# A change to a kernel

A Trainium2 kernel in raw Bass for eight cores. Each change is traced through the code before it is run; then its result is given, and at the end why.

## The inputs

From the reference program:

~~~python
kernel_name = 'mk_seq_preln_d1_jaxref_1024_e22fb6'
def setup_inputs(seed: int = 0):
    np.random.seed(seed)
    _w = jnp.asarray
    def _L0_attn_setup():
        import jax, jax.numpy as jnp
        import numpy as np
        import math
        D_MODEL, HEADS, KQ = (1024, 16, 64)
        B, S = (4, 2048)
        key = jax.random.key(seed)
        k0, k1, k2, k3, k4 = jax.random.split(key, 5)
        scale = D_MODEL ** (-0.5)
        return {'x_BSE': jax.random.normal(k0, (B, S, D_MODEL), dtype=jnp.float32), 'w_q': jax.random.normal(k1, (D_MODEL, HEADS, KQ), dtype=jnp.float32) * scale, 'w_k': jax.random.normal(k2, (D_MODEL, HEADS, KQ), dtype=jnp.float32) * scale, 'w_v': jax.random.normal(k3, (D_MODEL, HEADS, KQ), dtype=jnp.float32) * scale, 'w_o': jax.random.normal(k4, (D_MODEL, HEADS, KQ), dtype=jnp.float32) * scale}
    _L0_attn_in = _L0_attn_setup()
    def _L0_ffn_setup():
        import jax, jax.numpy as jnp
        import numpy as np
        N_HEADS = 4
        RAILS = 64
        RAIL_W = 16
        MULT = 4
        N_EMBD = RAILS * RAIL_W
        B, T = (4, 2048)
        key = jax.random.key(seed)
        k1, k2, k3, k4 = jax.random.split(key, 4)
        x = jax.random.normal(k1, (B, T, N_EMBD), dtype=jnp.float32)
        rail_maker = jax.random.normal(k2, (N_HEADS, RAILS, RAIL_W, RAIL_W), dtype=jnp.float32) * 0.02
        rail_up_proj = jax.random.normal(k3, (N_HEADS, RAILS, RAIL_W * MULT, RAIL_W), dtype=jnp.float32) * 0.02
        w_cproj = jax.random.normal(k4, (N_EMBD, N_EMBD * MULT * N_HEADS), dtype=jnp.float32) * 0.02
        return {'x': x, 'rail_maker': rail_maker, 'rail_up_proj': rail_up_proj, 'w_cproj': w_cproj}
    _L0_ffn_in = _L0_ffn_setup()
    _d = {
        "L0_attn_x_BSE": _L0_attn_in["x_BSE"],
        "L0_attn_w_q": _L0_attn_in["w_q"],
        "L0_attn_w_k": _L0_attn_in["w_k"],
        "L0_attn_w_v": _L0_attn_in["w_v"],
        "L0_attn_w_o": _L0_attn_in["w_o"],
        "L0_ffn_rail_maker": _L0_ffn_in["rail_maker"],
        "L0_ffn_rail_up_proj": _L0_ffn_in["rail_up_proj"],
        "L0_ffn_w_cproj": _L0_ffn_in["w_cproj"],
    }
    _x0 = _d["L0_attn_x_BSE"]
    _d["L0_attn_x_BSE"] = jax.random.normal(jax.random.fold_in(jax.random.key(seed), 1), (16, 2048, 1024), dtype=_x0.dtype)
    del _x0
    return _d
~~~

## The kernel

This version passes the check below. Parts that the changes do not touch are left out, as marked.

~~~python
import numpy as np
import ml_dtypes
import concourse.bass as bass
import concourse.mybir as mybir
from concourse.bass_utils import run_bass_kernel_spmd
F32 = mybir.dt.float32
BF16 = mybir.dt.bfloat16
AF = mybir.ActivationFunctionType
ALU = mybir.AluOpType
AX = mybir.AxisListType
S = 2048
E = 1024
NCH = 8
NPAIR = 8
MSHIFT = 60.0
STEPS = [(b, kt) for b in range(4) for kt in range(4 * b + 4)]
NST = len(STEPS)
NIT = NPAIR * NST
DIAG = [i for i, (b, kt) in enumerate(STEPS) if kt >= 4 * b]
BLOCK_END = {i: b for i, (b, kt) in enumerate(STEPS) if kt == 4 * b + 3}
NU = 64
UNITS = [(0, 0), (0, 1), (1, 0), (1, 1), (0, 2), (0, 3), (1, 2), (1, 3)]
UNITS += [(g, tt) for g in range(2, 16) for tt in range(4)]
FIRST = {g: UNITS.index((g, 0)) for g in range(16)}
LAST = {UNITS.index((g, 3)): g for g in range(16)}
SB = 16512
O_X = 0
O_R = (65536, 98304)
O_SL = (131072, 147456)
O_P = 163840
O_DN = 172032
O_W = 180224
O_STG = 188416
O_XC = 196608
O_MEAN = 204800
O_RS = 206848
O_CONST = 208896
UNIT_MM = {"K": 8, "Q": 8, "V": 32, "NK": 4, "NQ": 4, "NX": 1, "BC": 2, "RL": 16, "M": 8, "E": 8, "O": 8}
UNIT_COST = {"K": 4, "Q": 4, "V": 1.3, "NK": 2, "NQ": 2, "NX": 1, "BC": 1, "RL": 1, "M": 4, "E": 4, "O": 4}
def pair_units(s, p):
    names = ["K0", "Q0", "K1", "Q1", "K2", "Q2", "K3", "Q3", "V0", "NK0", "NQ0", "V1", "NX0", "V2", "V3", "BC0"]
    return [(nm[:-1], s, p, int(nm[-1])) for nm in names]
def plan(s):
    if s == 0:
        before = []
        names = ["K0", "Q0", "V0", "K1", "Q1", "K2", "Q2", "K3", "Q3", "NK0", "NQ0", "NX0"]
        for nm in names:
            before.append((nm[:-1], s, 0, int(nm[-1])))
        before.append(("BC", s, 0, 0))
    else:
        before = pair_units(s, 0)
    by_step = []
    for p in range(NPAIR - 1):
        us = pair_units(s, p + 1)
        if s == 0 and p == 0:
            us = [("V", 0, 0, i) for i in range(1, 4)] + us + [("RL", 0, 0, i) for i in range(8)]
        items = [(u, j) for u in us for j in range(UNIT_MM[u[0]])]
        total = sum(UNIT_COST[u[0]] for u, j in items)
        width = [512 - 128 * max(0, kt - 4 * b) for b, kt in STEPS]
        chunks = [[] for _ in STEPS]
        done, t, upto = 0.0, 0, width[0] / sum(width)
        for u, j in items:
            while done / total >= upto and t < NST - 1 and (j == 0 or u[0] not in ("NK", "NQ")):
                t += 1
                upto += width[t] / sum(width)
            chunks[t].append((u, j))
            done += UNIT_COST[u[0]]
        by_step += chunks
    own = [[] for _ in STEPS]
    for i in range(64):
        own[12 + i * 12 // 64].append((("O", s, 0, i // 8), i % 8))
        own[24 + i * 8 // 64].append((("O", s, 1, i // 8), i % 8))
    for i in range(32):
        own[32 + i * 8 // 32].append((("O", s, 2, i // 8), i % 8))
    own[35] += [(("M", s, 1, 0), j) for j in range(8)]
    own[38] += [(("E", s, 1, 0), j) for j in range(8)]
    by_step += own
    behind = [("O", s, 2, ec) for ec in range(4, 8)] + [("O", s, 3, ec) for ec in range(4)]
    behind += [("M", s, 1, 1)] + [("O", s, 3, ec) for ec in range(4, 8)] + [("E", s, 1, 1)]
    return before, by_step, behind
SUMS_BEFORE = {
    ("K", 0): [(k, sp, h) for sp in range(2) for h in range(2) for k in "ME"],
    ("Q", 0): [("M", 2, 0), ("E", 2, 0), ("M", 2, 1), ("E", 2, 1), ("M", 3, 0)],
    ("V", 0): [("E", 3, 0), ("M", 3, 1), ("E", 3, 1)],
}
PLAN = [plan(0), plan(1)]
UID = {}
for _s in range(2):
    _b, _st, _h = PLAN[_s]
    for _u in _b:
        UID[_u] = len(UID)
    for _c in _st:
        for _u, _j in _c:
            if _j == 0:
                UID[_u] = len(UID)
    for _u in _h:
        UID[_u] = len(UID)
NF = len(UID)
def ln_index(s, second, sp):
    return 4 * (2 * s + second) + sp - 4
FF_NORMS = [
    {0: (0, 1, 2), 2: (0, 1, 3), 8: (1, 0, 0), 14: (1, 0, 1), 20: (1, 0, 2), 26: (1, 0, 3)},
    {0: (1, 1, 2), 2: (1, 1, 3)},
]
LN_ORDER = [(s, second, sp) for s in range(2) for second in range(2) for sp in range(4)][4:]
LI = {}
for _s in range(2):
    for _k in sorted(FF_NORMS[_s]):
        LI[FF_NORMS[_s][_k]] = len(LI)
def build_program():
    nc = bass.Bass("TRN2", target_bir_lowering=False)
    xt = nc.dram_tensor("xt", [2, E, S], F32, kind="ExternalInput").ap()
    wqkv = nc.dram_tensor("wqkv", [NPAIR, 3, 128, 1024], F32, kind="ExternalInput").ap()
    wo = nc.dram_tensor("wo", [128, 8192], F32, kind="ExternalInput").ap()
    wcp = nc.dram_tensor("wcp", [16, 128, 8192], F32, kind="ExternalInput").ap()
    mkT = nc.dram_tensor("mkT", [128, 1024], F32, kind="ExternalInput").ap()
    upT = nc.dram_tensor("upT", [128, 4096], F32, kind="ExternalInput").ap()
    y = nc.dram_tensor("y", [2, E, S], F32, kind="ExternalOutput").ap()
    wcpb = nc.dram_tensor("wcpb", [16, 128, 8192], BF16, kind="Internal").ap()
    wob = nc.dram_tensor("wob", [128, 8192], BF16, kind="Internal").ap()
    railsd = nc.dram_tensor("railsd", [128, 4096], BF16, kind="Internal").ap()
# ... lines 122 to 141 left out
    def sb(name, shape, dt, off):
        return nc.alloc_sbuf_tensor_at(name, shape, dt, offset=SB + off)
    xbuf = sb("xbuf", [128, 16384], F32, O_X)
    lnt = [sb("ln1_0", [128, 16384], BF16, O_R[0]), sb("ln1_1", [128, 16384], BF16, O_R[1])]
# ... lines 146 to 155 left out
    ks = [sb("ks%d" % i, [128, 2048], BF16, O_SL[i] + 4096) for i in range(2)]
    vs = [sb("vs%d" % i, [128, 4096], BF16, O_SL[i] + 8192) for i in range(2)]
    wot = [sb("wot%d" % i, [128, 8192], BF16, O_SL[i]) for i in range(2)]
    wff = [sb("wff%d" % i, [128, 8192], BF16, O_SL[i]) for i in range(2)]
# ... lines 160 to 166 left out
    sq = {"K": sb("sqk", [128, 2048], BF16, O_XC), "Q": sb("sqq", [128, 2048], BF16, O_XC + 4096)}
# ... lines 168 to 186 left out
    psS = nc.alloc_psum_tensor("psS", [128, 2048], F32)
    psA = nc.alloc_psum_tensor("psA", [128, 1024], F32)
    psF = nc.alloc_psum_tensor("psF", [128, 1024], F32)
    def fbank(uid):
        return psF[:, 512 * (uid % 2):512 * (uid % 2) + 512]
    def cbank(n):
        b = n % 3
        return psF[:, 0:512] if b == 2 else psA[:, 512 * b:512 * b + 512]
    lbank = psF[:, 512:1024]
    from contextlib import ExitStack
    stack = ExitStack()
    def sem(name):
        return stack.enter_context(nc.semaphore(name))
# ... lines 200 to 208 left out
    w_in = {"K": sem("wk_in"), "Q": sem("wq_in"), "V": sem("wv_in")}
# ... lines 210 to 227 left out
    d_rc = sem("d_rc")
    avt_ev = sem("avt_ev")
# ... lines 230 to 252 left out
    c_add = sem("c_add")
    def slot(s, p):
        return (s + p) % 2
    def wff_of(s, g):
        return wff[(slot(s, 7) + g) % 2]
    def ends(chunk):
        return [u for u, j in chunk if j == UNIT_MM[u[0]] - 1]
    def ln_src(key, c):
        s, second, sp = key
        if s == 1 and not second:
            return stg[c % 4][:]
        return xbuf[:, c * 2048 + sp * 512:c * 2048 + sp * 512 + 512]
    def ln_dst(key, c):
        s, second, sp = key
        t = ln2[s] if second else lnt[s]
        return t[:, c * 2048 + sp * 512:c * 2048 + sp * 512 + 512]
    def diag_index(T):
        return (T // NST) * len(DIAG) + DIAG.index(T % NST)
    def width(it):
        b, kt = STEPS[it % NST]
        return 512 - 128 * max(0, kt - 4 * b)
    def block_index(s, it):
        if 0 <= it < NIT and it % NST in BLOCK_END:
            return (s * NPAIR + it // NST) * 4 + BLOCK_END[it % NST]
        return None
    NV = 6
    def n_mean_bank(sp):
        return psS[:, 512 * sp:512 * sp + 512]
    def n_sqr_bank(sp):
        return psA[:, 512 * (sp % 2):512 * (sp % 2) + 512]
    def wait_unit_out(eng, u):
        eng.wait_ge(f_out[UID[u] % 2], UID[u] // 2 + 1)
    def wait_unit_mm(eng, u):
        eng.wait_ge(f_mm, UID[u] + 1)
    def wait_mean_mm(eng, key):
        if ("M",) + key in UID:
            wait_unit_mm(eng, ("M",) + key)
        else:
            eng.wait_ge(l_mm, 2 * LI[key] + 1)
    def wait_square_mm(eng, key):
        if ("E",) + key in UID:
            wait_unit_mm(eng, ("E",) + key)
        else:
            eng.wait_ge(l_mm, 2 * LI[key] + 2)
    def wait_var(eng, key):
        if ("E",) + key in UID:
            wait_unit_out(eng, ("E",) + key)
        else:
            eng.wait_ge(l_var, LI[key] + 1)
    def tensor(pe):
        def unit(u, j):
            kind, s, p, i = u
            uid = UID[u]
            ps = fbank(uid)
            n = s * NPAIR + p
            end = j == UNIT_MM[kind] - 1
            if j == 0:
# ... lines 310 to 319 left out
            if kind in ("K", "Q"):
                w = wk if kind == "K" else wq
                mm = pe.matmul(ps, w[:, 128 * j:128 * j + 128],
                               lnt[s][:, j * 2048 + i * 512:j * 2048 + i * 512 + 512],
                               start=(j == 0), stop=end)
            elif kind == "V":
                tt, c = divmod(j, 8)
                tok = c * 2048 + i * 512 + tt * 128
                mm = pe.matmul(ps[:, 128 * tt:128 * tt + 128], lnt[s][:, tok:tok + 128],
                               wv[:, 128 * c:128 * c + 128], start=(c == 0), stop=(c == 7))
            elif kind in ("NK", "NQ"):
                if j == 0:
                    pe.wait_ge(sq_ev, 8 * n + 7 + (kind == "NQ"))
                mm = pe.matmul(ps[32 * j:32 * j + 32, :], ind[:], sq[kind[1]][:, 512 * j:512 * j + 512],
                               start=True, stop=True, tile_position=(0, 32 * j))
            elif kind == "NX":
                pe.wait_ge(sp_ev, 2 * n + 2)
                mm = pe.matmul(ps[0:2, 0:8], grp[:, 4:6], spread[:], start=True, stop=True)
            elif kind == "BC":
                if j == 0:
                    pe.wait_ge(bd_ev, n + 1)
                mm = pe.matmul(ps[:, 4 * j:4 * j + 4], sel[:, 128 * j:128 * j + 128], bd[:, 0:4],
                               start=True, stop=True)
            elif kind == "RL":
# ... lines 344 to 346 left out
                G = 4 * i + g
                mm = pe.matmul(ps[32 * t:32 * t + 32, 128 * g:128 * g + 128],
                               mkb[32 * t:32 * t + 32, 32 * G:32 * G + 32],
                               upb[32 * t:32 * t + 32, 128 * G:128 * G + 128],
                               start=True, stop=True, tile_position=(32 * t, 32 * t))
            elif kind == "O":
                if i == 0 and j == 0:
                    pe.wait_ge(wo_in, 16 * (s + 1))
                    pe.wait_ge(avt_ev, (s * NPAIR + 7) * 4 + p + 1)
                mm = pe.matmul(ps, wot[1 - slot(s, 7)][:, 1024 * j + 128 * i:1024 * j + 128 * i + 128],
                               avt[s][:, j * 2048 + p * 512:j * 2048 + p * 512 + 512],
                               start=(j == 0), stop=end)
            else:
# ... lines 360 to 362 left out
                else:
                    pe.wait_ge(ln_sq, 8 * k + j + 1)
                mm = pe.matmul(ps, onesm[:], xc[:, 512 * j:512 * j + 512], start=(j == 0), stop=end)
            if end:
                mm.then_inc(f_mm, 1)
        def scores(s, it):
            p, t = divmod(it, NST)
            b, kt = STEPS[t]
            T = s * NIT + it
            w = width(it)
            sl = slot(s, p)
            if t == 0:
                wait_unit_out(pe, ("K", s, p, 3))
                wait_unit_out(pe, ("Q", s, p, 3))
            if it >= 2:
                pe.wait_ge(p_exp, T - 1)
            elif it == 0 and s == 1:
                pe.wait_ge(gelu, 2 * NU)
            for hh in range(2):
                mm = pe.matmul(
                    psS[:, (T % 2) * 1024 + 512 * hh + 512 - w:(T % 2) * 1024 + 512 * hh + 512],
                    ks[sl][64 * hh:64 * hh + 64, 128 * kt:128 * kt + 128],
                    qs[sl][64 * hh:64 * hh + 64, 512 * b + 512 - w:512 * b + 512],
                    start=True, stop=True)
            mm.then_inc(sc_mm, 1)
        def values(s, it):
            p, t = divmod(it, NST)
            b, kt = STEPS[t]
            T = s * NIT + it
            w = width(it)
            bi = (s * NPAIR + p) * 4 + b
            sl = slot(s, p)
            if s == 0 and p == 0:
                if kt == 4 * b:
                    wait_unit_out(pe, ("V", s, p, b))
            elif t == 0:
                wait_unit_out(pe, ("V", s, p, 3))
                wait_unit_out(pe, ("V", s, p, 2))
            if it == 0:
                pe.wait_ge(ones_set, 2 * (s + 1))
            if kt == 0 and bi > 0:
                pe.wait_ge(d_cp, bi)
                pe.wait_ge(n_cp, bi)
            if kt >= 4 * b:
                pe.wait_ge(p_mask, diag_index(T) + 1)
            elif it >= NIT - 2:
                pe.wait_ge(p_exp, T + 1)
            for hh in range(2):
                mm = pe.matmul(
                    psA[:, 512 * hh + 512 - w:512 * hh + 512],
                    vs[sl][:, 256 * kt + 128 * hh:256 * kt + 128 * hh + 128],
                    pt[T % 4][:, 512 * hh + 512 - w:512 * hh + 512],
                    start=(kt == 0), stop=(kt == 4 * b + 3))
            if kt == 4 * b + 3:
                mm.then_inc(av_blk, 1)
        def rail(s, u, h):
            g, tt = UNITS[u]
            G = 2 * g + h
            c = G % 8
            qn = (s * NU + u) * 2 + h
            if qn > s * 2 * NU:
                pe.wait_ge(gelu, qn)
            else:
                pe.wait_ge(p_exp, (s + 1) * NIT)
# ... lines 427 to 435 left out
        def norm_sum(key, square):
            k = ln_index(*key)
            if square:
                pe.wait_ge(l_mean, LI[key] + 1)
            elif LI[key] > 0:
                pe.wait_ge(l_var, LI[key])
            for c in range(NCH):
                pe.wait_ge(ln_sq if square else ln_cast, 8 * k + c + 1)
                mm = pe.matmul(lbank, onesm[:], xc[:, 512 * c:512 * c + 512],
                               start=(c == 0), stop=(c == 7))
            mm.then_inc(l_mm, 1)
# ... lines 447 to 464 left out
        for s in range(2):
            before, by_step, behind = PLAN[s]
            if s == 1:
                pe.wait_ge(c_add, NU * NCH)
# ... lines 469 to 477 left out
            for it in range(NIT + 2):
                if it < NIT:
                    scores(s, it)
                    for u, j in by_step[it]:
                        unit(u, j)
                if it >= 3 and STEPS[(it - 3) % NST][1] == 0:
                    values(s, it - 3)
                if it >= 2 and STEPS[(it - 2) % NST][1] != 0:
                    values(s, it - 2)
            for u in behind:
# ... lines 488 to 491 left out
                for j in range(UNIT_MM[u[0]]):
                    unit(u, j)
            pe.wait_ge(d_cp, (s + 1) * NPAIR * 4)
            pe.wait_ge(n_cp, (s + 1) * NPAIR * 4)
            for u in range(NU):
                g, tt = UNITS[u]
                if u == FIRST[g]:
                    pe.wait_ge(wff_in[(slot(s, 7) + g) % 2], 16 * (8 * s + g // 2 + 1))
                for ec in range(NCH):
                    if ec == 0 and u - 1 in FF_NORMS[s]:
# ... lines 502 to 522 left out
    def scalar(act):
        def cast(key, c):
            s, second, sp = key
            k = ln_index(*key)
            if c == 0:
                if k > 0:
                    wait_square_mm(act, LN_ORDER[k - 1])
                if second:
                    wait_unit_out(act, ("O", s, sp, 7))
                    wait_unit_out(act, ("O", s, sp, 6))
                elif s == 0:
                    act.wait_ge(x_in[sp], 32)
            act.copy(xc[:, 512 * c:512 * c + 512], ln_src(key, c)).then_inc(ln_cast, 1)
        def mean_out(key, ps, out):
            k = ln_index(*key)
            wait_mean_mm(act, key)
            if k > 0:
                act.wait_ge(ln_done, 8 * k)
            act.copy(mean[:], ps)
            act.activation(rs[:], ps, AF.Square).then_inc(out, 1)
        def rstd(key):
            k = ln_index(*key)
            wait_var(act, key)
            act.activation(rs[:], rs[:], AF.Ln, bias=crow[:, 0:1]).then_inc(ln_log, 1)
            act.wait_ge(ln_log, k + 1)
            act.activation(rs[:], rs[:], AF.Exp, scale=-0.5).then_inc(ln_rs, 1)
        def unit(u):
            kind, s, p, i = u
            uid = UID[u]
            if kind == "K":
                wait_unit_mm(act, u)
                act.copy(ks[slot(s, p)][:, 512 * i:512 * i + 512], fbank(uid)).then_inc(f_out[uid % 2], 1)
            elif kind == "M":
                mean_out((s, p, i), fbank(uid), f_out[uid % 2])
        def bound(s, p):
            n = s * NPAIR + p
            act.wait_ge(pr_ev, n + 1)
            act.activation(lpr[:], pr[:], AF.Ln).then_inc(lpr_ev, 1)
            act.wait_ge(lpr_ev, n + 1)
            act.activation(bd[:], lpr[:], AF.Exp, scale=0.5).then_inc(bd_ev, 1)
        def exps(s, it):
            p, t = divmod(it, NST)
            b, kt = STEPS[t]
            T = s * NIT + it
            w = width(it)
            n = s * NPAIR + p
            if t == 0:
                wait_unit_out(act, ("BC", s, p, 0))
            act.wait_ge(sc_mm, T + 1)
            for hh in range(2):
# ... lines 573 to 577 left out
        def den_out(bi):
            act.wait_ge(av_blk, bi + 1)
            if bi >= 2:
                act.wait_ge(avt_ev, bi - 1)
            act.copy(dt_[bi % 2][0:64, :], psA[64:128, 0:512])
            act.copy(dt_[bi % 2][64:128, :], psA[0:64, 512:1024]).then_inc(d_cp, 1)
        def gelus(s, u, h):
            qn = (s * NU + u) * 2 + h
            act.wait_ge(r_mm, qn + 1)
            if u == 1 and h == 0:
                act.wait_ge(avt_ev, (s + 1) * NPAIR * 4)
            act.activation(hT[u % 2][:, 2048 * h:2048 * h + 2048], psS[:], AF.Gelu).then_inc(gelu, 1)
        def first_squares(sp, h):
            act.wait_ge(x_in[2 * sp + h], 16)
            if sp >= 2 and h == 0:
                act.wait_ge(n_sqr, sp - 1)
            for c in range(4 * h, 4 * h + 4):
                xs = xbuf[:, c * 2048 + sp * 512:c * 2048 + sp * 512 + 512]
                act.activation(nsq[sp % 2][:, 512 * c:512 * c + 512], xs, AF.Square).then_inc(n_sq, 1)
        def first_mean(sp):
            act.wait_ge(n_mean, sp + 1)
            if sp >= 2:
                act.wait_ge(n_mul, NV * (sp - 1))
                act.wait_ge(n_mulg, (NCH - NV) * (sp - 1))
            act.activation(nrs[sp % 2][:], n_mean_bank(sp), AF.Square).then_inc(n_msq, 1)
        def first_rstd(sp):
            act.wait_ge(n_var, sp + 1)
            act.activation(nrs[sp % 2][:], nrs[sp % 2][:], AF.Ln, bias=crow[:, 0:1]).then_inc(n_log, 1)
            act.wait_ge(n_log, sp + 1)
            act.activation(nrs[sp % 2][:], nrs[sp % 2][:], AF.Exp, scale=-0.5).then_inc(n_rs, 1)
        def first_q_out(i):
            u = ("Q", 0, 0, i)
            wait_unit_mm(act, u)
            act.copy(qs[slot(0, 0)][:, 512 * i:512 * i + 512], fbank(UID[u])).then_inc(f_out[UID[u] % 2], 1)
        def first_v_out():
            u = ("V", 0, 0, 0)
            wait_unit_mm(act, u)
            vv = vs[slot(0, 0)][:, 0:1024].rearrange("p (t c) -> p t c", c=256)
            pv = fbank(UID[u]).rearrange("p (t c) -> p t c", c=128)
            act.copy(vv[:, :, 0:64], pv[:, :, 0:64])
            act.copy(vv[:, :, 192:256], pv[:, :, 64:128]).then_inc(f_out[UID[u] % 2], 1)
        act.wait_ge(crow_set, 1)
        act.copy(crow[:, 1:2], crow[:, 0:1])
# ... lines 621 to 623 left out
            first_mean(sp)
            first_rstd(sp)
        unit(("K", 0, 0, 0))
        first_squares(2, 0)
        first_squares(2, 1)
        first_mean(2)
        first_rstd(2)
        first_squares(3, 0)
        first_q_out(0)
        first_squares(3, 1)
        first_mean(3)
        first_rstd(3)
        first_v_out()
        for i in range(1, 4):
            unit(("K", 0, 0, i))
            first_q_out(i)
        for s in range(2):
            before, by_step, behind = PLAN[s]
            for u in before:
                if u[0] == "BC":
                    bound(s, 0)
                if s == 1:
                    unit(u)
            for it in range(NIT + 2):
                p, t = divmod(it, NST)
                if it < NIT:
                    exps(s, it)
                    if p == 7 and 26 <= t < 34:
                        cast((s, 1, 0), t - 26)
                    for u in ends(by_step[it]):
                        unit(u)
                    if p < 7 and (("V", s, p + 1, 3), 0) in by_step[it]:
                        bound(s, p + 1)
                    if p == 7 and t == 39:
                        rstd((s, 1, 0))
                bi = block_index(s, it - 2)
                if bi is not None:
                    den_out(bi)
            for c in range(NCH):
                cast((s, 1, 1), c)
            for u in behind:
                unit(u)
            gelus(s, 0, 0)
            gelus(s, 0, 1)
            rstd((s, 1, 1))
            for u in range(NU):
                if u - 1 in FF_NORMS[s]:
                    mean_out(FF_NORMS[s][u - 1], lbank, l_mean)
                if u in FF_NORMS[s] and FF_NORMS[s][u][1] == 1:
                    for c in range(NCH):
                        cast(FF_NORMS[s][u], c)
                if u + 1 < NU:
                    gelus(s, u + 1, 0)
                    gelus(s, u + 1, 1)
                if u - 1 in FF_NORMS[s]:
                    rstd(FF_NORMS[s][u - 1])
    def vector(dve):
        def squares(key):
            k = ln_index(*key)
            wait_mean_mm(dve, key)
            for c in range(NCH):
                dve.tensor_mul(xc[:, 512 * c:512 * c + 512], xc[:, 512 * c:512 * c + 512],
                               xc[:, 512 * c:512 * c + 512]).then_inc(ln_sq, 1)
        def variance(key, ps, out):
            wait_square_mm(dve, key)
            if ("M",) + key in UID:
                wait_unit_out(dve, ("M",) + key)
            else:
                dve.wait_ge(l_mean, LI[key] + 1)
            dve.tensor_tensor(rs[:], ps, rs[:], ALU.subtract).then_inc(out, 1)
        def normed(key, c0, n):
            s, second, sp = key
            k = ln_index(*key)
            if c0 == 0:
                dve.wait_ge(ln_rs, k + 1)
            lag = min(2, n - 1)
            for i in range(n + lag):
                c = c0 + i
                if i < n:
                    if s == 1 and not second:
                        m = 16 * sp + 8 + c
                        dve.wait_ge(st_in[m % 4], 16 * (m // 4 + 1))
                    if 8 * k + c >= 4:
                        dve.wait_ge(ln_done, 8 * k + c - 3)
                    dve.tensor_tensor(stg[c % 4][:], ln_src(key, c), mean[:], ALU.subtract).then_inc(ln_sub, 1)
                c -= lag
                if c >= c0:
                    dve.wait_ge(ln_sub, 8 * k + c + 1)
                    dve.tensor_tensor(ln_dst(key, c), stg[c % 4][:], rs[:], ALU.mult).then_inc(ln_done, 1)
        def unit(u):
            kind, s, p, i = u
            uid = UID[u]
            ps = fbank(uid)
            out = f_out[uid % 2]
            n = s * NPAIR + p
            if kind == "Q":
                wait_unit_mm(dve, u)
                dve.tensor_copy(qs[slot(s, p)][:, 512 * i:512 * i + 512], ps).then_inc(out, 1)
            elif kind == "V":
                wait_unit_mm(dve, u)
                vv = vs[slot(s, p)][:, 1024 * i:1024 * i + 1024].rearrange("p (t c) -> p t c", c=256)
                pv = ps.rearrange("p (t c) -> p t c", c=128)
                dve.tensor_copy(vv[:, :, 0:64], pv[:, :, 0:64])
                dve.tensor_copy(vv[:, :, 192:256], pv[:, :, 64:128]).then_inc(out, 1)
            elif kind in ("NK", "NQ"):
                q = kind == "NQ"
                wait_unit_mm(dve, u)
                dve.reduce_max(gmx[:, q:q + 1], ps, axis=AX.X).then_inc(out, 1)
                if n > 0:
                    wait_unit_mm(dve, ("NX", (n - 1) // NPAIR, (n - 1) % NPAIR, 0))
                wait_unit_out(dve, u)
                dve.tensor_scalar(spread[:, 4 * q:4 * q + 4], grp[:, 0:4], gmx[:, q:q + 1], None,
                                  ALU.mult).then_inc(sp_ev, 1)
            elif kind == "NX":
                wait_unit_mm(dve, u)
                dve.tensor_copy(nmx[:], ps[0:2, 0:8]).then_inc(out, 1)
                wait_unit_out(dve, u)
                dve.reduce_max(kmx[:], nmx[:, 0:4], axis=AX.X).then_inc(km_ev, 1)
                dve.wait_ge(km_ev, n + 1)
                dve.tensor_scalar(pr[:], nmx[:, 4:8], kmx[:, 0:1], 1e-18,
                                  ALU.mult, ALU.max).then_inc(pr_ev, 1)
            elif kind == "BC":
                wait_unit_mm(dve, u)
                dve.tensor_scalar(bias[n % 2][:], ps[:, 0:8], -0.125, MSHIFT,
                                  ALU.mult, ALU.add).then_inc(out, 1)
            elif kind == "RL":
                wait_unit_mm(dve, u)
                dve.tensor_copy(railt[:, 512 * i:512 * i + 512], ps).then_inc(out, 1)
            elif kind == "O":
                wait_unit_mm(dve, u)
                if i == 0:
                    dve.wait_ge(x_in[2 * p], 16 * (s + 1))
                    dve.wait_ge(x_in[2 * p + 1], 16 * (s + 1))
                xx = xbuf[:, i * 2048 + p * 512:i * 2048 + p * 512 + 512]
                dve.tensor_add(xx, xx, ps).then_inc(out, 1)
            elif kind == "M":
                squares((s, p, i))
            elif kind == "E":
                variance((s, p, i), ps, out)
        def mask(s, it):
            T = s * NIT + it
            w = width(it)
            dve.wait_ge(p_exp, T + 1)
            pv = pt[T % 4].ap().rearrange("p (h q) -> p h q", h=2)[:, :, 512 - w:640 - w]
            dve.tensor_tensor(pv, pv, mask2.ap().rearrange("p (h q) -> p h q", h=2),
                              ALU.mult).then_inc(p_mask, 1)
        def num_out(bi):
            dve.wait_ge(av_blk, bi + 1)
            if bi >= 2:
                dve.wait_ge(avt_ev, bi - 1)
            dve.tensor_copy(nt[bi % 2][0:64, :], psA[0:64, 0:512])
            dve.tensor_copy(nt[bi % 2][64:128, :], psA[64:128, 512:1024]).then_inc(n_cp, 1)
        def den_reciprocal(bi, r):
            if r == 0:
                dve.wait_ge(d_cp, bi + 1)
            dve.reciprocal(dt_[bi % 2][:, 128 * r:128 * r + 128],
                           dt_[bi % 2][:, 128 * r:128 * r + 128]).then_inc(d_rc, 1)
# ... lines 781 to 787 left out
            dve.wait_ge(n_sqr, sp + 1)
            dve.tensor_tensor(nrs[sp % 2][:], n_sqr_bank(sp), nrs[sp % 2][:], ALU.subtract).then_inc(n_var, 1)
            for i in range(NCH):
                c = (i + NV) % NCH
                dve.tensor_tensor(nst[c][:], xbuf[:, c * 2048 + sp * 512:c * 2048 + sp * 512 + 512],
                                  n_mean_bank(sp), ALU.subtract).then_inc(n_sub, 1)
            dve.wait_ge(n_rs, sp + 1)
            for c in range(NV):
                if c % 3 == 0:
                    dve.wait_ge(n_sub, NCH * sp + NCH - NV + c + 3)
                dve.tensor_tensor(lnt[0][:, c * 2048 + sp * 512:c * 2048 + sp * 512 + 512], nst[c][:],
                                  nrs[sp % 2][:], ALU.mult).then_inc(n_mul, 1)
        dve.memset(crow[:, 0:1], 1e-5).then_inc(crow_set, 1)
        dve.memset(onesf[:], 1.0 / 1024.0).then_inc(onesf_set, 1)
        dve.wait_ge(consts_in, 80)
        for sp in range(4):
            first_norm(sp)
        for s in range(2):
            before, by_step, behind = PLAN[s]
            for u in before:
                if s == 1 or u[0] not in ("Q", "V"):
                    unit(u)
            for it in range(NIT + 2):
                if it >= 1 and (it - 1) % NST in DIAG and it - 1 < NIT:
                    mask(s, it - 1)
                if it < NIT:
                    for u in ends(by_step[it]):
                        unit(u)
                bi = block_index(s, it - 2)
                if bi is not None:
                    num_out(bi)
                for r in range(4):
                    bi = block_index(s, it - 3 - r)
                    if bi is not None:
                        den_reciprocal(bi, r)
            for j, u in enumerate(behind):
                if j < 4:
                    den_reciprocal((s + 1) * NPAIR * 4 - 1, j)
                unit(u)
                if 4 <= j < 8:
                    normed((s, 1, 0), 2 * j - 8, 2)
            for u in range(NU):
                for ec in range(NCH):
                    n = (s * NU + u) * NCH + ec
                    g, tt = UNITS[u]
                    xx = xbuf[:, ec * 2048 + tt * 512:ec * 2048 + tt * 512 + 512]
                    dve.wait_ge(c_mm, n + 1)
                    dve.tensor_add(xx, xx, cbank(u * NCH + ec)).then_inc(c_add, 1)
                    if u == 0:
                        normed((s, 1, 1), ec, 1)
                    if ec == 0 and u - 1 in FF_NORMS[s]:
                        squares(FF_NORMS[s][u - 1])
                    if ec == 5 and u - 1 in FF_NORMS[s]:
                        variance(FF_NORMS[s][u - 1], lbank, l_var)
                    if u - 2 in FF_NORMS[s]:
                        normed(FF_NORMS[s][u - 2], ec, 1)
    def gpsimd(gp):
        def w_load(kind, n):
            i = ("K", "Q", "V").index(kind)
            gp.dma_start((wk, wq, wv)[i][:], wqkv[n % NPAIR, i]).then_inc(w_in[kind], 16)
        def square(u):
            kind, s, p, i = u
            n = s * NPAIR + p
            wait_unit_out(gp, u)
            if i == 0 and n > 0:
                wait_unit_mm(gp, ("N" + kind, (n - 1) // NPAIR, (n - 1) % NPAIR, 0))
            src = (ks if kind == "K" else qs)[slot(s, p)][:, 512 * i:512 * i + 512]
            gp.tensor_tensor(sq[kind][:, 512 * i:512 * i + 512], src, src, ALU.mult).then_inc(sq_ev, 1)
        def unit(u):
            kind, s, p, i = u
            if kind in ("K", "Q"):
                square(u)
            if kind in ("K", "Q", "V") and i == 3 and p < 7:
                wait_unit_mm(gp, u)
                w_load(kind, s * NPAIR + p + 1)
        def product(s, bi):
            gp.wait_ge(d_rc, 4 * bi + 4)
            gp.wait_ge(n_cp, bi + 1)
            p, b = divmod(bi - s * NPAIR * 4, 4)
            if s == 0 and p == 3 and b == 0:
                gp.wait_ge(rail_st, 16)
            gp.tensor_tensor(avt[s][:, p * 2048 + b * 512:p * 2048 + b * 512 + 512],
                             nt[bi % 2][:], dt_[bi % 2][:], ALU.mult).then_inc(avt_ev, 1)
        def staged_casts(key):
            k = ln_index(*key)
            wait_square_mm(gp, LN_ORDER[k - 1])
            for c in range(NCH):
                m = 16 * key[2] + c
                gp.wait_ge(st_in[m % 4], 16 * (m // 4 + 1))
                gp.tensor_copy(xc[:, 512 * c:512 * c + 512], stg[c % 4][:]).then_inc(ln_cast, 1)
        def first_products(sp):
            gp.wait_ge(n_rs, sp + 1)
            gp.wait_ge(n_sub, NCH * sp + NCH - NV)
            for c in range(NV, NCH):
                gp.tensor_tensor(lnt[0][:, c * 2048 + sp * 512:c * 2048 + sp * 512 + 512], nst[c][:],
                                 nrs[sp % 2][:], ALU.mult).then_inc(n_mulg, 1)
        gp.wait_ge(x_in[1], 16)
        for kind in ("K", "Q", "V"):
            w_load(kind, 0)
        for s in range(2):
            before, by_step, behind = PLAN[s]
            for i in range(2):
                vv = vs[i].ap().rearrange("p (t c) -> p t c", c=256)
                gp.memset(vv[:, :, 64:192], 1.0).then_inc(ones_set, 1)
            if s == 0:
                first_products(0)
                first_products(1)
            for u in before:
                if s == 0 and (u[0], u[3]) == ("Q", 0):
                    first_products(2)
                if s == 0 and (u[0], u[3]) == ("K", 1):
                    first_products(3)
                unit(u)
            if s == 0:
                gp.dma_start(mkb[:], mkT).then_inc(mkup_in, 16)
                gp.dma_start(upb[:], upT).then_inc(mkup_in, 16)
            for it in range(NIT):
                p, t = divmod(it, NST)
                for u in ends(by_step[it]):
                    unit(u)
                if s == 0 and t in (6, 26):
                    i = 2 * p + (t == 26)
                    if i >= 4:
                        gp.wait_ge(wcp_st[i % 4], 16 * (i // 4))
                    gp.dma_start(wcpb[i], wcp[i]).then_inc(wcp_st[i % 4], 16)
                if s == 0 and p == 0 and t == 16:
                    gp.dma_start(wob, wo).then_inc(wob_st, 16)
                bi = block_index(s, it - 6)
                if bi is not None:
                    product(s, bi)
            product(s, (s + 1) * NPAIR * 4 - 1)
            if s == 0:
                for u in range(NU):
                    if u in FF_NORMS[s] and FF_NORMS[s][u][1] == 0:
                        staged_casts(FF_NORMS[s][u])
                gp.wait_ge(r_mm, 2 * NU)
                for kind in ("K", "Q", "V"):
                    w_load(kind, NPAIR)
                gp.wait_ge(c_mm, NU * NCH)
    def sync(sy):
        for dst, src in [(onesm, h_onesm), (mask2, h_mask), (ind, h_ind), (sel, h_sel), (grp, h_grp)]:
            sy.dma_start(dst[:], src.ap()).then_inc(consts_in, 16)
        def x_load(s, sp):
            xv = xbuf.ap().rearrange("p (c t) -> p c t", t=2048)
            xr = xt[s].rearrange("(c p) t -> p c t", p=128)
            for h in range(2):
                sy.dma_start(xv[:, 4 * h:4 * h + 4, 512 * sp:512 * sp + 512],
                             xr[:, 4 * h:4 * h + 4, 512 * sp:512 * sp + 512]).then_inc(x_in[2 * sp + h], 16)
        def stage(key, second_time, c):
            sp = key[2]
            k = ln_index(*key)
            m = 16 * sp + 8 * second_time + c
            if second_time:
                if c < 4:
                    sy.wait_ge(ln_cast, 8 * k + c + 5)
                else:
                    sy.wait_ge(ln_done, 8 * k + c - 3)
            elif c < 4:
                sy.wait_ge(ln_done, 8 * (k - 1) + c + 5)
            else:
                sy.wait_ge(ln_cast, 8 * k + c - 3)
            sy.dma_start(stg[m % 4][:], xt[1, 128 * c:128 * c + 128, 512 * sp:512 * sp + 512]
                         ).then_inc(st_in[m % 4], 16)
        def wff_load(s, g):
            sy.wait_ge(wcp_st[g % 4], 16 * (g // 4 + 1))
            sy.dma_start(wff_of(s, g)[:], wcpb[g]).then_inc(wff_in[(slot(s, 7) + g) % 2], 16)
        for sp in range(4):
            x_load(0, sp)
        for s in range(2):
            before, by_step, behind = PLAN[s]
            if s == 0:
                wait_unit_out(sy, ("RL", 0, 0, 6))
                wait_unit_out(sy, ("RL", 0, 0, 7))
                sy.dma_start(railsd, railt[:]).then_inc(rail_st, 16)
                sy.wait_ge(rail_st, 16)
            wait_unit_mm(sy, ("BC", s, 7, 0))
            sy.dma_start(rails[:], railsd).then_inc(rail_ld, 16)
            sy.wait_ge(av_blk, (s * NPAIR + 7) * 4)
            sy.wait_ge(wob_st, 16)
            sy.dma_start(wot[1 - slot(s, 7)][:], wob).then_inc(wo_in, 16)
            sy.wait_ge(av_blk, (s + 1) * NPAIR * 4)
            wff_load(s, 0)
            wait_unit_mm(sy, ("O", s, 3, 7))
            wff_load(s, 1)
            for u in range(NU):
                g, tt = UNITS[u]
                if u - 1 in LAST and LAST[u - 1] < 14:
                    sy.wait_ge(c_mm, (s * NU + u) * NCH)
                    wff_load(s, LAST[u - 1] + 2)
                if u in FF_NORMS[s] and FF_NORMS[s][u][1] == 0:
                    for c in range(8):
                        stage(FF_NORMS[s][u], 0, c)
                if u - 1 in FF_NORMS[s] and FF_NORMS[s][u - 1][1] == 0:
                    for c in range(8):
                        stage(FF_NORMS[s][u - 1], 1, c)
                if g == 15:
                    for ec in range(NCH):
                        sy.wait_ge(c_add, (s * NU + u) * NCH + ec + 1)
                        sy.dma_start(y[s, 128 * ec:128 * ec + 128, 512 * tt:512 * tt + 512],
                                     xbuf[:, ec * 2048 + tt * 512:ec * 2048 + tt * 512 + 512]
                                     ).then_inc(y_out[tt], 16)
                    if s == 0 and tt > 0:
                        sy.wait_ge(y_out[tt - 1], 128)
                        x_load(1, tt - 1)
            if s == 0:
                sy.wait_ge(y_out[3], 128)
                x_load(1, 3)
        for tt in range(4):
            sy.wait_ge(y_out[tt], 256)
    block = stack.enter_context(nc.Block())
    block.tensor(tensor)
# ... lines 999 to 1002 left out
    stack.close()
    return nc
_NC_CACHE = {}
def _get_nc():
    if "nc" not in _NC_CACHE:
        _NC_CACHE["nc"] = build_program()
    return _NC_CACHE["nc"]
def _host_layouts(w_q, w_k, w_v, w_o, rail_maker, rail_up_proj, w_cproj):
    def by_pair(w):
        w = np.asarray(w, dtype=np.float32).reshape(8, 128, 8, 128)
        return w.transpose(2, 1, 0, 3).reshape(NPAIR, 128, 1024)
    wqkv_h = np.ascontiguousarray(np.stack([by_pair(w_k), by_pair(w_q), by_pair(w_v)], axis=1))
    woT = np.asarray(w_o, dtype=np.float32).reshape(E, E).T
# ... lines 1016 to 1023 left out
    for G in range(32):
        h4, g8 = divmod(G, 8)
        for t in range(4):
# ... lines 1027 to 1031 left out
            upT_h[32 * t + 16:32 * t + 32, 128 * G + 64:128 * G + 128] = up[h4, r1].T
    return wqkv_h, wo_h, wcp_h, mkT_h, upT_h
def kernel(L0_attn_x_BSE, L0_attn_w_q, L0_attn_w_k, L0_attn_w_v, L0_attn_w_o,
           L0_ffn_rail_maker, L0_ffn_rail_up_proj, L0_ffn_w_cproj):
# ... lines 1036 to 1042 left out
    for c in range(8):
        in_maps.append({
            "xt": np.ascontiguousarray(xt_full[2 * c:2 * c + 2]),
            "wqkv": wqkv_h, "wo": wo_h, "wcp": wcp_h, "mkT": mkT_h, "upT": upT_h,
# ... lines 1047 to 1049 left out
    out = np.concatenate(shards, axis=0)
    return np.ascontiguousarray(out.transpose(0, 2, 1)).astype(np.float32)
~~~

## The check

Each version is built for the chip and then run in the instruction-level simulator with its race detector on. The run must end, and the outputs must be finite and agree with the reference within bounds. A version can fail by a data race, a semaphore race, a deadlock, NaN or inf, wrong values, a read of memory that it has not written, or a refusal by the build. The simulator fills memory that was never written with NaN and refuses most reads of bytes that still belong to an earlier tile.

## Change 1, to the kernel above

~~~diff
--- before.py
+++ after.py
@@ -36,9 +36,11 @@
 O_RS = 206848
 O_CONST = 208896
 UNIT_MM = {"K": 8, "Q": 8, "V": 32, "NK": 4, "NQ": 4, "NX": 1, "BC": 2, "RL": 16, "M": 8, "E": 8, "O": 8}
-UNIT_COST = {"K": 4, "Q": 4, "V": 1.3, "NK": 2, "NQ": 2, "NX": 1, "BC": 1, "RL": 1, "M": 4, "E": 4, "O": 4}
+UNIT_COST = {"K": 4, "Q": 4, "V": 1.3, "NK": 3, "NQ": 3, "NX": 8, "BC": 4, "RL": 1, "M": 4, "E": 4, "O": 4}
 def pair_units(s, p):
-    names = ["K0", "Q0", "K1", "Q1", "K2", "Q2", "K3", "Q3", "V0", "NK0", "NQ0", "V1", "NX0", "V2", "V3", "BC0"]
+    names = ["K0", "Q0", "K1", "Q1", "K2", "Q2", "K3", "Q3", "NK0", "V0", "NQ0", "V1", "NX0", "V2", "V3", "BC0"]
+    if p == NPAIR - 1:
+        names = ["K0", "Q0", "K1", "Q1", "K2", "Q2", "K3", "Q3", "NK0", "NQ0", "NX0", "V0", "BC0"]
     return [(nm[:-1], s, p, int(nm[-1])) for nm in names]
 def plan(s):
     if s == 0:
@@ -53,20 +55,22 @@
     for p in range(NPAIR - 1):
         us = pair_units(s, p + 1)
         if s == 0 and p == 0:
-            us = [("V", 0, 0, i) for i in range(1, 4)] + us + [("RL", 0, 0, i) for i in range(8)]
+            us = [("V", 0, 0, i) for i in range(1, 4)] + [("RL", 0, 0, i) for i in range(8)] + us
         items = [(u, j) for u in us for j in range(UNIT_MM[u[0]])]
         total = sum(UNIT_COST[u[0]] for u, j in items)
         width = [512 - 128 * max(0, kt - 4 * b) for b, kt in STEPS]
         chunks = [[] for _ in STEPS]
         done, t, upto = 0.0, 0, width[0] / sum(width)
         for u, j in items:
-            while done / total >= upto and t < NST - 1 and (j == 0 or u[0] not in ("NK", "NQ")):
+            while (done / total >= upto or u[0] == "BC") and t < NST - 1 and (j == 0 or u[0] not in ("NK", "NQ")):
                 t += 1
                 upto += width[t] / sum(width)
             chunks[t].append((u, j))
             done += UNIT_COST[u[0]]
         by_step += chunks
     own = [[] for _ in STEPS]
+    for i in range(96):
+        own[i // 8].append((("V", s, 7, 1 + i // 32), i % 32))
     for i in range(64):
         own[12 + i * 12 // 64].append((("O", s, 0, i // 8), i % 8))
         own[24 + i * 8 // 64].append((("O", s, 1, i // 8), i % 8))
@@ -84,6 +88,18 @@
     ("V", 0): [("E", 3, 0), ("M", 3, 1), ("E", 3, 1)],
 }
 PLAN = [plan(0), plan(1)]
+def after_block(p, b):
+    if p == NPAIR - 1:
+        return 3
+    return (10, 6, 3, 6)[b]
+RECIPS = {}
+PRODUCTS = {}
+for _p in range(NPAIR):
+    for _b in range(4):
+        _end = _p * NST + max(i for i, (b, kt) in enumerate(STEPS) if b == _b)
+        for _r in range(4):
+            RECIPS.setdefault(_end + after_block(_p, _b) + _r, []).append((_p, _b, _r))
+        PRODUCTS.setdefault(_end + after_block(_p, _b) + 3, []).append((_p, _b))
 UID = {}
 for _s in range(2):
     _b, _st, _h = PLAN[_s]
@@ -392,7 +408,7 @@
             w = width(it)
             bi = (s * NPAIR + p) * 4 + b
             sl = slot(s, p)
-            if s == 0 and p == 0:
+            if p == 7 or (s == 0 and p == 0):
                 if kt == 4 * b:
                     wait_unit_out(pe, ("V", s, p, b))
             elif t == 0:
@@ -652,7 +668,7 @@
                         cast((s, 1, 0), t - 26)
                     for u in ends(by_step[it]):
                         unit(u)
-                    if p < 7 and (("V", s, p + 1, 3), 0) in by_step[it]:
+                    if p < 7 and t == NST - 3:
                         bound(s, p + 1)
                     if p == 7 and t == 39:
                         rstd((s, 1, 0))
@@ -721,10 +737,9 @@
                 dve.tensor_copy(qs[slot(s, p)][:, 512 * i:512 * i + 512], ps).then_inc(out, 1)
             elif kind == "V":
                 wait_unit_mm(dve, u)
-                vv = vs[slot(s, p)][:, 1024 * i:1024 * i + 1024].rearrange("p (t c) -> p t c", c=256)
-                pv = ps.rearrange("p (t c) -> p t c", c=128)
-                dve.tensor_copy(vv[:, :, 0:64], pv[:, :, 0:64])
-                dve.tensor_copy(vv[:, :, 192:256], pv[:, :, 64:128]).then_inc(out, 1)
+                vv = vs[slot(s, p)][:, 1024 * i:1024 * i + 1024].rearrange("p (t x c) -> p t x c", x=4, c=64)
+                pv = ps.rearrange("p (t x c) -> p t x c", x=2, c=64)
+                dve.tensor_copy(vv[:, :, 0:4:3, :], pv).then_inc(out, 1)
             elif kind in ("NK", "NQ"):
                 q = kind == "NQ"
                 wait_unit_mm(dve, u)
@@ -816,10 +831,9 @@
                 bi = block_index(s, it - 2)
                 if bi is not None:
                     num_out(bi)
-                for r in range(4):
-                    bi = block_index(s, it - 3 - r)
-                    if bi is not None:
-                        den_reciprocal(bi, r)
+                for p, b, r in RECIPS.get(it, []):
+                    if (p, b) != (7, 3):
+                        den_reciprocal((s * NPAIR + p) * 4 + b, r)
             for j, u in enumerate(behind):
                 if j < 4:
                     den_reciprocal((s + 1) * NPAIR * 4 - 1, j)
@@ -912,9 +926,9 @@
                     gp.dma_start(wcpb[i], wcp[i]).then_inc(wcp_st[i % 4], 16)
                 if s == 0 and p == 0 and t == 16:
                     gp.dma_start(wob, wo).then_inc(wob_st, 16)
-                bi = block_index(s, it - 6)
-                if bi is not None:
-                    product(s, bi)
+                for p2, b2 in PRODUCTS.get(it, []):
+                    if (p2, b2) != (7, 3):
+                        product(s, (s * NPAIR + p2) * 4 + b2)
             product(s, (s + 1) * NPAIR * 4 - 1)
             if s == 0:
                 for u in range(NU):
@@ -960,7 +974,7 @@
                 wait_unit_out(sy, ("RL", 0, 0, 7))
                 sy.dma_start(railsd, railt[:]).then_inc(rail_st, 16)
                 sy.wait_ge(rail_st, 16)
-            wait_unit_mm(sy, ("BC", s, 7, 0))
+            wait_unit_mm(sy, ("V", s, 7, 3))
             sy.dma_start(rails[:], railsd).then_inc(rail_ld, 16)
             sy.wait_ge(av_blk, (s * NPAIR + 7) * 4)
             sy.wait_ge(wob_st, 16)
~~~

### Trace

1. The hunks in order.
   - `UNIT_COST` and `pair_units`: NK, NQ, NX and BC cost more, NK0 comes before V0, and pair 7 keeps only V0.
   - `plan`: RL moves ahead of pair 1, BC is pushed to the last step, and V1..V3 of pair 7 enter `own` steps 0..11.
   - `after_block`, `RECIPS`, `PRODUCTS`: new tables giving the step of each `den_reciprocal` and `product`. They touch `dt_`, `nt`, `avt`, `d_rc` and `avt_ev`.
   - `values`: pair 7 waits per V unit.
   - `scalar`: `bound` moves to t = 37.
   - `vector`: V is evacuated by one copy with a strided view, and reciprocals follow `RECIPS`.
   - `gpsimd`: products follow `PRODUCTS`.
   - `sync`: the `rails` load waits for V(s,7,3) instead of BC.

2. Are costs and order still consistent for pair 0? For s = 0, p = 0 the total is 124.8 (V1..V3) + 128 (RL) + 256 (K, Q) + 24 + 8 + 166.4 + 8 = 715.2. The widths sum to 1280 + 3328 + 5376 + 7424 = 17408. V1..V3 end at 17.4%, about width 3037, which is step 7. The values of block 1 first need V1 at t = 8 and those of block 2 need V2 at t = 20. V1 ends near step 2, so no PE wait precedes its own producer.

3. RL is earlier. Its inputs `mkb` and `upb` come from DMAs issued after the `before` units, whose completion needs no RL. The PE wait on them is in left-out lines. `railt` is saved by sync after RL 6 and RL 7, and `product` for p == 3 still has `gp.wait_ge(rail_st, 16)`. No cycle appears.

4. BC and `bound`. With `u[0] == "BC"` the while loop runs to t = 39 and both j land there. ACT calls `bound(s, p + 1)` at t = 37, which waits `pr_ev` from NX. For p = 6 the total is 337.6, and NX ends at 288/337.6 = 85%, width 14850, step 33. For a middle pair NX ends near 82%, earlier still. So DVE has NX behind it in program order before it needs anything from ACT step 37. BC on PE at 39 waits `bd_ev`, and `exps` at t = 0 waits BC's output. The chain is acyclic.

5. NK before V0: `sq_ev` at 8n + 7 counts K0, Q0, ..., Q2, K3, which is still the order of the squares. NQ waits 8n + 8, which Q3 supplies. This holds.

6. V of pair 7. V1 fills steps 0..3, V2 4..7, V3 8..11, eight matmuls each step. Block 1 first needs V1 at t = 8, block 2 needs V2 at t = 20, and block 3 needs V3 at t = 36. `values` waits `("V", s, p, b)` at `kt == 4 * b`. O starts at step 12, so no unit interleaves with V in the two psF banks. The previous reader of `vs[slot(s,7)]` is pair 5, whose matmuls precede in PE order. The next `wv` load comes only after `r_mm` reaches 2 * NU, and `rails` waits V(s,7,3), whose UID is above that of BC(s,7,0). Those lines close the question.

7. V copy: destination `(t x c)` with x = 4, c = 64, slice `0:4:3` picks x = 0 and 3, shape [128, 4, 2, 64]; the source is [128, 4, 2, 64]. Columns 0:64 and 192:256 are written as before, leaving the ones in 64:192. VectorE may read one PSUM input, and the output is SBUF. It is legal.

8. `RECIPS` by hand for p < 7.
   - Block 0 ends at t = 3: offset 10, reciprocals 13..16, product 16.
   - Block 1 ends at 11: offset 6, 17..20, product 20.
   - Block 2 ends at 23: offset 3, 26..29, product 29.
   - Block 3 ends at 39: offset 6, 45..48, which is t = 5..8 of the next pair, product at t = 8.
   
   The next pair's block 0 starts at 13 when that pair is below 7, so groups of four stay separate.

9. Is there a deadlock through `avt_ev`? `num_out(bi)` waits `avt_ev >= bi - 1`, product bi - 2. Block 1 at t = 13 needs the previous pair's block 3, product t = 8. Block 2 at 25 needs block 0, 16. Block 3 at t = 1 of the next pair needs block 1, 20. The next block 0 at t = 5 needs block 2, 29. All are earlier. The O wait at step 12 of pair 7 needs pair 7 block 0, product t = 9. No cycle.

10. The pair 6 to pair 7 boundary. For p = 6, b = 3, `_end` = 279, offset 6: reciprocals r = 0..3 at 285, 286, 287, 288, that is t = 5, 6, 7, 8 of pair 7. For p = 7, b = 0, `_end` = 283 and `after_block` returns 3: reciprocals at 286, 287, 288, 289, that is t = 6, 7, 8, 9. The groups overlap. Does `d_rc` still identify the block?

11. Take s = 0. Pair 6 block 3 is bi = 27, pair 7 block 0 is bi = 28. Before t = 5 `d_rc` ends at 4 * 27 = 108. The issue order on DVE is: 27 r0 (109); 27 r1 (110), 28 r0 (111); 27 r2 (112), 28 r1 (113); 27 r3 (114), 28 r2 (115); 28 r3 (116). In each list p = 6 was appended first, as the loop order gives.

12. `product(s, 27)` waits `gp.wait_ge(d_rc, 4 * bi + 4)` = 112. That value is reached by 27 r2. The instruction 27 r3, which rewrites `dt_[1][:, 384:512]` in place, raises `d_rc` only to 114. The product reads all of `dt_[1]`. Its other wait, `n_cp >= 28`, was met by `num_out(27)` at t = 1, before the reciprocals.

13. Could anything else hold GpSimd back until 27 r3? At pair 7 the GpSimd units are V and O, M, E; `unit` there does nothing for V with p = 7. The DMA at t = 6 waits only `wcp_st`. Earlier Pool instructions carry no later DVE count. The engines are independent and synchronise only through semaphores, as the Trainium skill's architecture page says. So the read of columns 384:512 and the write of 27 r3 are unordered. A reader that goes first multiplies by the raw denominator there.

14. The same in s = 1 with bi = 59: wait 240, reached by r2. `product(28)` waits 116, which is 28 r3, so that one is covered. `d_rc` has one incrementing engine in order, so the fault is in what the count stands for, not in mixed increments.

15. Ranking: the remaining hunks trace clean. The first fault is the `dt_[1]` access by `product(s, 27)` against the fourth reciprocal of the same block, present on any schedule as a missing order. Wrong values in pair 6 could follow, but the race detector should report the unordered pair first. The forecast is a data race.

Verdict before the run: it fails with a data race (chance of passing: 4 in 100).

### Result

The version failed with a data race.

~~~text
RaceCondition: Single-core race (core 0)
READ(dt1_81) without proper synchronization with prior op WRITE(dt1_81) which is DVE instruction #480, but this READ is only synchronized with DVE instructions through #478.
Prior Instruction I-23503 : DVE Reciprocal out=[dt.float32@dt1_81_set+384:[[512, 128], [1, 128]]] in=[dt.float32@dt1_81_set+384:[[512, 128], [1, 128]]]  update:S[d_rc]++1
Current Instruction I-27456 :  PL TensorTensor out=[dt.bfloat16@avt_0_46_set+13824:[[16384, 128], [1, 512]]] in=[dt.float32@nt1_83_set:[[512, 128], [1, 512]], dt.float32@dt1_81_set:[[512, 128], [1, 512]]] op=AluOpType.mult  update:S[avt_ev]++1
~~~

## Trying a fix

Steps 10 to 13 found this: product(s, 27), I-27456, reads dt1 up to DVE #478, while I-23503, #480, still rewrites columns 384:512. A repair must complete pair 6's block 3 reciprocals before pair 7's first one. Moving only that group earlier keeps pair 7's schedule and the d_rc numbering.

~~~diff
--- before.py
+++ after.py
@@ -91,4 +91,6 @@
 def after_block(p, b):
     if p == NPAIR - 1:
+        return 3
+    if p == NPAIR - 2 and b == 3:
         return 3
     return (10, 6, 3, 6)[b]
~~~

Pair 6 block 3 now has its reciprocals at t = 2..5 of pair 7 and its product at t = 5; block 0 keeps 6..9. Thus d_rc = 112 again stands for 27 r3, and 240 for 59 r3. num_out(27) at t = 1 still comes first, and avt_ev only rises sooner, so no new cycle appears. The remaining risk is a fault behind this one in the moved RL, V or rails work, partly in left-out lines. Chance of passing: 89 in 100.

The patched version passed the check.

The run confirms the forecast; the patched version was not run on a chip. The patch cures the fault in both sequences. It gives up three steps of the delay that the change gave pair 6 block 3, whose product moves from t = 8 to t = 5. The cause's "A repair must complete" is too strong: making that product wait for the count of its own fourth reciprocal would also order the read. The printed lines show no second place to mend.

## Why change 1 failed

The rule comes from the code: `gp.wait_ge(d_rc, 4 * bi + 4)` is right for every block only if each block's four reciprocals are counted before the next block's first.

The old loop kept this. Each block but a sequence's last, which is done later in `behind`, had its reciprocals at its end plus 3 to 6, and ends are at least 4 steps apart.

A chip could be harmed too: the Trainium skill's architecture page calls unsynced access a real hazard.

The trace in hindsight. The forecast was right, and steps 10 to 12 decided it.

Two side numbers are wrong. Step 4 says "step 33"; its width 14850 is where NX's cost ends, but `chunks` places an item by the cost before it. NX begins at 280/337.6, about 14438, below the 14592 reached at step 32, so it sits in step 32. Step 4 also says "near 82%"; 371.2/462.4 is 80.3%. Neither changes the conclusion, as both lie before step 37.

Step 3 leaned on a PE wait in left-out lines, and step 6 took the `rails` load as safe although the allocation of `rails` is left out too. The patched version keeps the change's other hunks and passes, which settles the doubts over RL, `rails`, BC, the V copy and `avt_ev` for the simulator, though no run tested any of them alone. The message does not show the s = 1 twin of step 14; the patch covers it as well, since `after_block` does not depend on s.

To carry over. When a change gives blocks different delays on one cumulative semaphore, list the increments across each boundary where the delay changes, and check that the waited count is not reached before the block's own last increment.
